# A change to a kernel

A Trainium2 kernel in raw Bass. Each change is traced through the code before it is run; then its result is given, and at the end why.

## The inputs

From the reference program:

~~~python
kernel_name = 'mk_macaron_d1_jaxref_r8_72c62c'
~~~

The reference program's inputs, by name, type and shape:

~~~text
L0_attn_x: float32 [4, 512, 256]
L0_attn_wq_codes: float32 [256, 2048]
L0_attn_wq_scales: float32 [8, 2048]
L0_attn_bq: float32 [2048]
L0_attn_wk_codes: float32 [256, 2048]
L0_attn_wk_scales: float32 [8, 2048]
L0_attn_bk: float32 [2048]
L0_attn_wv_codes: float32 [256, 2048]
L0_attn_wv_scales: float32 [8, 2048]
L0_attn_bv: float32 [2048]
L0_attn_wo_codes: float32 [2048, 256]
L0_attn_wo_scales: float32 [64, 256]
L0_attn_bo: float32 [256]
L0_ffn_router_w: float32 [16, 256]
L0_ffn_gate_w: float32 [16, 256, 128]
L0_ffn_up_w: float32 [16, 256, 128]
L0_ffn_down_w: float32 [16, 128, 256]
L0_ffn_shared_gate_w: float32 [256, 256]
L0_ffn_shared_up_w: float32 [256, 256]
L0_ffn_shared_down_w: float32 [256, 256]
~~~

## The kernel

This version passes the check below. Parts that the changes do not touch are left out, as marked.

~~~python
from contextlib import ExitStack
import concourse.bass as bass
from concourse import mybir
P = 128
F32 = mybir.dt.float32
F32R = mybir.dt.float32r
BF16 = mybir.dt.bfloat16
F16 = mybir.dt.float16
I32 = mybir.dt.int32
U32 = mybir.dt.uint32
ALU = mybir.AluOpType
ACT = mybir.ActivationFunctionType
AX_X = mybir.AxisListType.X
SP_ENGINE = mybir.EngineType.SP
PE_ENGINE = mybir.EngineType.PE
POOL_ENGINE = mybir.EngineType.Pool
B, S, D = 4, 512, 256
NTOK = B * S
NT = NTOK // P
KT = D // P
H, HD = 16, 128
QB = S // P
NE, TOPK, FE, FS = 16, 2, 128, 256
HG = 4
NG = H // HG
UNITS = B * H
LN_EPS = 1e-5
ROOT_SEED = float(0x5F3759DF)
SM_SCALE = float(HD) ** -0.5
P_SCALE = 2.0 ** 15
RUNS = 3
SEG = RUNS * NE
REGION = NTOK + P
SPARE = NE * REGION
XROWS = SPARE + P
FILL = P * NE // P
NR = 48
NPAIR = NR // 2
W_SH = KT * 2 * FS + (FS // P) * D
W_EX = KT * 2 * FE + D
CH = W_EX
SH_CHUNKS = W_SH // CH
NCHUNK = SH_CHUNKS + NE
STAGES = 4
RESULTS = 3
EARLY = (1, 2)
FIRST_PRE = 3
SECOND_PRE = 9
PART = 2 * HD
PARTS_G = 4 * HG
C_ID, C_IOTA, C_S = 0, 128, 144
C_T = C_S + SEG + 1
C_FILL = C_T + 2
C_ROW = C_FILL + 2
WORDS = NR // 4
C_NEED = C_ROW + NPAIR + WORDS
C_N = C_NEED + NPAIR
GROUPS = (1, 3) + 5 * (4,)
FIRST_RUN = 4
assert ((QB - 1) * S * TOPK - NE * (P - 1)) / P > 2 * FIRST_RUN - 1
MOST = 20
assert ((QB - 1) * S * TOPK + NE * (P - 1)) // P <= 2 * MOST
# ... lines 63 to 68 stand in the diff
O_SMALL = O_Z + NE * 2 * W_EX
O_T1 = O_Z + 25600
R_WORDS = O_SMALL + 3072
Y_WORDS = NT * D
O_PM = Y_WORDS
O_RAW = O_PM + QB * S
WORK = O_RAW + 3 * CH
def wait(eng, sem, value):
    if value > 0:
        eng.wait_ge(sem, value)
class Carver:
    def __init__(self, tensor, start=0):
        self.t, self.at = tensor, start
    def cut(self, words):
        a = self.t[:, self.at:self.at + words]
        self.at += words
        return a
class Steps:
    def __init__(self, eng, sem):
        self.eng, self.sem, self.n = eng, sem, 0
    def did(self, ins):
        ins.then_inc(self.sem, 1)
        self.n += 1
    def settle(self):
        self.eng.wait_ge(self.sem, self.n)
    def link(self, ins):
        self.did(ins)
        self.settle()
class Views:
    pass
SEMAPHORES = (
    "cst_in rw_in rw tri b_in bo_in bo bias w_hi w_lo e_in dv av pool_steps "
    "pre_in pre_mul pre_out "
    "rstd0 rstda rstd1 ve0 vea ve1 lnact xn_act0 xn_acta xn_act1 xn_dve0 xn_dvea xn_dve1 xn_pool1 "
    "xt0 xta xt1 xt_hi0 xt_hia xt_hi1 xt_lo0 xt_loa xt_lo1 "
    "lg0 lg1 lg_sb rk_sb l_read0 l_read1 hot0 hot1 e2 rank0 rank1 cnt pos0 pos1 posp "
    "tt row behind need there blank fill0 gpos empty fill1 scat0 scat_3 toff0 toff1 "
    "gu silu h h_hi h_lo dn x_add "
    "r_xt r_xhi r_xlo r_gu r_silu r_h r_ht "
    "r_hhi r_hlo r_dn r_ev comb0 comb1 out "
    "wprep q k v s o y q_hi q_lo k_hi k_lo v_hi v_lo max exp sums rsum p_a p_b cast_pool o_hi o_lo y_add sh_out sh_in"
).split()
def build(nc, t):
    with ExitStack() as ctx:
        def sb(name, shape, dt=F32):
            return ctx.enter_context(nc.sbuf_tensor(name, shape, dt))
        m = Views()
        m.X = sb("X", [P, NT, D])
        with nc.sbuf_tensor("under_sh", [P, O_SH], F32), \
             nc.sbuf_tensor("turned0", [P, 2, 2, 2, QB, P], F16) as turned0, \
             nc.sbuf_tensor("under_1", [P, O_T1 - O_SH - QB * S], F32), \
             nc.sbuf_tensor("turned1", [P, 2, 2, 2, QB, P], F16) as turned1:
            m.turned = (turned0, turned1)
        R = sb("R", [P, R_WORDS], F32R)
        work = sb("work", [P, WORK])
        cst = sb("cst", [P, C_N])
        m.cst = cst
        m.ident = cst[:, C_ID:C_ID + P]
        m.iota = cst[:, C_IOTA:C_IOTA + NE]
        m.tri = sb("tri", [P, P], BF16)
        m.one = sb("one", [P, P], BF16)
        m.stats = sb("stats", [P, QB, 6])
        m.mv = sb("mv", [P, NT, 2])
        m.ln = sb("ln", [P, 2, 4, QB])
        m.rstd = sb("rstd", [P, 2, NT])
        m.rw = sb("rw", [P, KT, 2, NE], F32R)
        m.A = sb("A", [P, NT + 1, NE], BF16)
        m.hot = sb("hot", [P, 2, TOPK, QB, NE])
        m.lg = sb("lg", [P, QB, NE])
        m.top = sb("top", [P, QB, 8])
        m.idx = sb("idx", [P, QB, 8], U32)
        m.dl = sb("dl", [P, 3, NT])
        m.wt = sb("wt", [P, TOPK, NT])
        m.pos = sb("pos", [P, TOPK, NT], I32)
        tab = sb("tab", [P, 2 * SEG + 2 + NE + QB])
        runs = sb("runs", [P, QB * NE + 4 * SEG])
        m.tt = sb("tt", [P, 4])
        m.gpos = sb("gpos", [P, TOPK, NT], I32)
        m.fill = sb("fill", [P, 1], I32)
        m.toff = sb("toff", [1, NPAIR], I32)
        m.words = sb("words", [1, WORDS], I32)
        m.need = sb("need", [1, B * RESULTS], I32)
        m.bias = sb("bias", [P, 3, H])
        soft = sb("soft", [P, 3, QB])
        m.mx, m.sm, m.ri = (soft[:, i, :] for i in range(3))
        m.bank = [ctx.enter_context(nc.psum_tensor(f"bank{i}", [P, 512], F32)) for i in range(8)]
        m.xs_dram = [nc.dram_tensor(f"xs_dram{f}", (XROWS, D), F32, kind="Internal").ap() for f in range(2)]
        m.xs_words = [xs.rearrange("n (d w) -> (n d) w", w=1) for xs in m.xs_dram]
        m.y_tiles = nc.dram_tensor("y_tiles", (NR * P, D), F32, kind="Internal").ap()
        m.sh_dram = nc.dram_tensor("sh_dram", (P, 2 * W_SH), F32, kind="Internal").ap()
        m.w_dram = nc.dram_tensor("w_dram", (NE, P, 2 * W_EX), F32, kind="Internal").ap()
        m.xT = R[:, O_XT:O_SH].rearrange("p (l k n) -> p l k n", l=2, k=KT)
        m.any_rows = [R[:, at:at + NT * D].bitcast(F32) for at in (O_XT, O_Z)]
        m.Wsh = R[:, O_SH:O_Z].rearrange("p (l n) -> p l n", l=2)
        m.sh_words = R[:, O_SH:O_Z].bitcast(F32)
        m.We = R[:, O_Z:O_SMALL].rearrange("p (e l n) -> p e l n", e=NE, l=2)
        c = Carver(R, O_SMALL)
        m.hT = c.cut(2 * 2 * S).rearrange("p (j l n) -> p j l n", j=2, l=2)
        c = Carver(R, O_SMALL)
        m.xsT = c.cut(2 * 2 * 2 * KT * P).rearrange("p (b l j n) -> p b l j n", b=2, l=2, j=2)
        m.hrT = c.cut(2 * 2 * 2 * P).rearrange("p (b l n) -> p b l n", b=2, l=2)
        c = Carver(R, O_Z)
        m.Wv = c.cut(2 * 2 * KT * HG * HD).rearrange("p (g l k n) -> p g l k n", g=2, l=2, k=KT)
        m.V = c.cut(2 * 2 * QB * HG * HD).rearrange("p (i l b n) -> p i l b n", i=2, l=2, b=QB)
        m.Wh = c.cut(HG * 3 * 2 * PART).rearrange("p (h a l n) -> p h a l n", h=HG, a=3, l=2)
        m.qT = c.cut(2 * S).rearrange("p (l n) -> p l n", l=2)
        m.kT = c.cut(2 * S).rearrange("p (l n) -> p l n", l=2)
        m.PT = c.cut(2 * QB * S).rearrange("p (l b n) -> p l b n", l=2, b=QB)
        m.oT = c.cut(2 * S).rearrange("p (l n) -> p l n", l=2)
        assert c.at == O_T1 and O_T1 + QB * S <= R_WORDS and QB * S <= 2 * W_SH
        Yw = work[:, 0:Y_WORDS]
        m.rows = Yw.rearrange("p (t d) -> p t d", t=NT)
        m.sg_later = m.rows[:, NT - 4:NT, :].rearrange("p (j i) d -> p j i d", j=2)
        m.yb = Yw[:, 0:TOPK * QB * D].rearrange("p (b k t d) -> p b k t d", b=1, k=TOPK, t=QB)
        m.yx = R[:, O_Z:O_Z + TOPK * QB * D].bitcast(F32).rearrange("p (k t d) -> p k t d", k=TOPK, t=QB)
        m.xna = Yw[:, TOPK * QB * D:2 * TOPK * QB * D].rearrange("p (b t d) -> p b t d", b=2, t=QB)
        m.pre_raw = Yw[:, 0:2 * W_EX].rearrange("p (b n) -> p b n", b=2)
        m.pre_w = Yw[:, 2 * W_EX:4 * W_EX].rearrange("p (l n) -> p l n", l=2)
        m.bo = Yw[:, 4 * W_EX:4 * W_EX + D]
        Pw = work[:, O_PM:O_RAW]
        m.planes = Pw.bitcast(F16).rearrange("p (q l n) -> p q l n", q=QB, l=2)
        m.tri_one = Pw[:, 0:2 * P]
        m.rwT = Pw[:, 2 * P:2 * P + KT * NE].rearrange("p (k e) -> p k e", k=KT)
        c = Carver(runs)
        m.count = c.cut(QB * NE).rearrange("p (q e) -> p q e", q=QB)
        m.upto = c.cut(SEG).bitcast(I32).rearrange("p (r e) -> p r e", r=RUNS)
        m.length, m.cum, m.ahead = c.cut(SEG), c.cut(SEG), c.cut(SEG)
        c = Carver(tab)
        m.begin, m.shift, m.own, m.skipped = c.cut(SEG + 1), c.cut(SEG), c.cut(NE), c.cut(QB)
        assert CH <= 4 * D
        m.sg_first = Pw[:, 4 * D:4 * D + 2 * S].rearrange("p (j n) -> p j n", j=2)
        c = Carver(Pw)
        m.dnb = c.cut(RESULTS * 2 * D).rearrange("p (b n) -> p b n", b=RESULTS)
        m.hr = c.cut(4 * P).rearrange("p (b j n) -> p b j n", b=2, j=2)
        Rw = work[:, O_RAW:WORK]
        m.stg = [Rw[:, i * CH:(i + 1) * CH] for i in range(3)] + [Pw[:, 0:CH]]
        c = Carver(Rw, 3 * CH - 3 * QB * NE)
        m.lg_sb = c.cut(2 * QB * NE)
        m.rk_sb = c.cut(QB * NE)
        m.hT2 = m.xT[:, :, :, 0:S].rearrange("p l j n -> p j l n")
        m.raw = Rw[:, 0:2 * 4 * PART].rearrange("p (c b n) -> p c b n", c=2, b=4)
        s = {}
        def sem(name):
            s[name] = ctx.enter_context(nc.semaphore(name if len(name) > 2 else f"a_{name}"))
            return s[name]
        for name in SEMAPHORES:
            sem(name)
        m.x_in = [sem(f"x_in{i}") for i in range(QB)]
        m.staged = [sem(f"staged{i}") for i in range(STAGES)]
        m.xs_in = [sem(f"xs_in{i}") for i in range(NT // 2)]
        m.put = [sem(f"put{i}") for i in range(RESULTS)]
        m.y_first = [sem(f"y_first{i}") for i in range(B)]
        m.y_in = [sem(f"y_in{i}") for i in range(B)]
        m.raw_in = [sem(f"raw_in{i}") for i in range(4)]
        m.flipped = [sem(f"flip{h}") for h in range(2)]
        block = ctx.enter_context(nc.Block())
        @block.sync
        def _(sp):
            sync_program(nc, sp, t, m, s)
        @block.gpsimd
        def _(pool):
            pool_program(nc, pool, m, s)
        @block.scalar
        def _(act):
            act_program(nc, act, t, m, s)
        @block.vector
        def _(dve):
            dve_program(nc, dve, m, s)
        @block.tensor
        def _(pe):
            pe_program(nc, pe, m, s)
XS_F = 32 * (NR // NT)
PUT_F = 16 * (NPAIR // RESULTS)
STORE_AT = 11
PART_AT = {13: 0, 15: 1, 17: 2, 19: 3}
COUNT = (2 * QB * NE, 2 * QB * NE + NT * NE)
TABLE = (COUNT[1], COUNT[1] + NPAIR + WORDS)
def chunk_place(m, c):
    if c < SH_CHUNKS:
        return [m.Wsh[:, l, c * CH:(c + 1) * CH] for l in range(2)]
    return [m.We[:, c - SH_CHUNKS, l, :] for l in range(2)]
def shared_banks(f, step):
    return (6, 0) if f == 0 and step < EARLY[0] else (0, 6)
def shared_place(m, f, k):
    if k < 2 * EARLY[f]:
        return m.sg_first[:, k % 2].rearrange("p (i d) -> p i d", i=2)
    return m.sg_later[:, k % 2]
def turned_h(m, f, step):
    return m.hT2 if (f, step) == (1, 1) else m.hT
LANDING = {(0, 0): 0, (0, 2): 2, (0, 3): 3, (1, 0): 0, (1, 1): 1}
def landing(m, f, b, k, i):
    if (f, b) in LANDING:
        q, half = LANDING[f, b], i % 2
        at = q * S + half * D
        return m.xT[:, k, i // 2, at:at + D].bitcast(F32)
    if (f, b) == (1, B - 1):
        return m.yx[:, k, i, :]
    return m.yb[:, 0, k, i, :]
def s_bank(m, qb):
    return m.bank[2 + qb]
def halves(a):
    return a.rearrange("p (i d) -> p i d", i=2)
def batch_of(u):
    return (u // HG) % B
def group_of(u):
    return u // (HG * B)
LATE = {2: ("Ta", 1, 0), 3: ("V", 4), 4: ("V", 6), 6: ("Ta", 2, 0), 7: ("V", 8), 8: ("V", 10),
        10: ("Ta", 3, 0), 11: ("V", 12), 12: ("V", 14),
        55: ("V", 58), 56: ("T1", 0, 0), 57: ("L1", 0), 58: ("V", 61), 59: ("V", 63), 60: ("T1", 1, 0),
        61: ("L1", 1), 63: ("T1", 2, 0)}
END = {2: ("Ta", 1, 1), 3: ("V", 5), 4: ("V", 7), 6: ("Ta", 2, 1), 7: ("V", 9), 8: ("V", 11),
       10: ("Ta", 3, 1), 11: ("V", 13), 12: ("V", 15)}
END.update({t: ("V", t + 3) for t in range(13, 53)})
END.update({53: ("V", 56), 54: ("V", 57), 55: ("V", 59), 56: ("T1", 0, 1), 57: ("V", 60), 58: ("V", 62),
            59: ("R1", 0), 60: ("T1", 1, 1), 62: ("R1", 1), 63: ("T1", 2, 1)})
PERIODS = UNITS + 2
COMBINE = {2: (2, 0), 3: (2, 1), 6: (3, 0), 7: (3, 1)}
STATS = {0: ("a", 1), 4: ("a", 2), 8: ("a", 3), 54: ("1", 0), 58: ("1", 1)}
STATS_END = {61: ("1", 2)}
CHOOSE = {57: 0, 61: 1}
CHOSEN = {59: 0, 62: 1}
RSTD = {u + 1: x for u, x in list(STATS.items()) + list(STATS_END.items())}
def weight_work():
    work = {1: [("o", 0, 0)], 2: [("o", 0, 1)], 3: [("o", 0, 2)], 4: [("o", 0, 3)]}
    for g in range(1, NG):
        first = 16 * g
        for hh in range(HG):
            at = 4 + hh // 2 if g == 1 else first - 8 + hh // 2
            work.setdefault(at, []).append(("v", g, hh))
        for hh in range(HG):
            work.setdefault(first - HG + hh, []).extend([("q", g, hh), ("k", g, hh)])
        for hh in range(HG):
            work.setdefault(first + max(0, hh - 1), []).append(("o", g, hh))
    return work
WEIGHTS_AT = weight_work()
FETCH_LAST = {1: (0, 1, 2), 2: (3, 4, 5), 3: (6, 7)}
BIAS_O = {18: (0,), 19: (1, 2), 20: (3,)}
PRESPLIT = {21: 0, 22: 1, 23: 2, 26: 3, 27: 4, 33: 5, 34: 6, 35: 7, 36: 8, 37: 9, 38: 10, 39: 11, 42: 12, 43: 13,
            49: 14, 50: 15}
assert sorted(PRESPLIT.values()) == list(range(NE))
EMPTY_FROM = 3
def part_of(kind, g, hh):
    return g * PARTS_G + {"v": hh, "q": HG + 2 * hh, "k": HG + 2 * hh + 1, "o": 3 * HG + hh}[kind]
def whole_block(m, u, l, kb):
    return m.turned[u % 2][:, :, :, l, kb, :]
def whole_into(m, l, kb):
    return m.PT[:, l, kb, :].rearrange("p (h q n) -> p h q n", h=2, q=2)
def sync_program(nc, sp, t, m, s):
    def x_load(q):
        sp.dma_start(m.X[:, QB * q:QB * q + QB, :], t["x"][q * S:(q + 1) * S, :]
                     .rearrange("(p t) d -> p t d", p=P)).then_inc(m.x_in[q], 16)
    def chunk(c):
        wait(sp, s["w_lo"], c - STAGES + 1)
        sp.dma_start(m.stg[c % STAGES], t["ffn_w"][:, c * CH:(c + 1) * CH]).then_inc(m.staged[c % STAGES], 16)
    x_load(0)
    x_load(1)
    sp.dma_start(m.cst[:], t["consts"]).then_inc(s["cst_in"], 16)
    sp.dma_start(m.rwT[:], t["router"].rearrange("p (k e) -> p k e", k=KT)).then_inc(s["rw_in"], 16)
    x_load(2)
    sp.dma_start(m.tri_one, t["tri_one"]).then_inc(s["cst_in"], 16)
    chunk(0)
    x_load(3)
    chunk(1)
    chunk(2)
    sp.dma_start(m.bias[:], t["attn_bias"].rearrange("p (a h) -> p a h", a=3)).then_inc(s["b_in"], 16)
    sp.dma_start(m.xs_dram[0][SPARE:XROWS, :], t["empty"][:, 0:D]).then_inc(s["empty"], 16)
    def empty_spare():
        sp.dma_start(m.xs_dram[1][SPARE:XROWS, :], t["empty"][:, 0:D]).then_inc(s["empty"], 16)
    def flip(u, half):
        sp.wait_ge(s["p_a"], QB * u + 2 * half + 2)
        sp.wait_ge(s["p_b"], QB * u + 2 * half + 2)
        wait(sp, s["cast_pool"], 8 * (u - 1))
        sp.dma_start_transpose(m.turned[u % 2][:, half].rearrange("p q l b n -> p (q l b) n"),
                               m.planes[:, 2 * half:2 * half + 2].rearrange("p q l n -> p (q l n)"))\
            .then_inc(m.flipped[half], 16)
    def store(f, p):
        sp.wait_ge(s["r_ev"], NPAIR * f + p + 1)
        if f == 0 and p == FIRST_RUN:
            sp.wait_ge(s["blank"], 16 * BLANKS)
        sp.dma_start(m.y_tiles[2 * p * P:(2 * p + 2) * P, :].rearrange("(j p) d -> p j d", p=P),
                     m.dnb[:, p % RESULTS].rearrange("p (j d) -> p j d", j=2)).then_inc(m.put[p % RESULTS], 16)
    def part(n):
        b = n % 4
        wait(sp, s["wprep"], n - 3)
        sp.dma_start(m.raw[:, :, b, :], t["parts"][n].rearrange("p (c n) -> p c n", c=2)).then_inc(m.raw_in[b], 16)
    def tile_loads(f):
        sp.wait_ge(s[f"toff{f}"], 1)
        sp.wait_ge(s["scat0"], 16 * TOPK * (NT - QB) * (f + 1))
        done = 0
        for group in GROUPS:
            if done == FIRST_RUN:
                sp.wait_ge(s["scat_3"], 16 * TOPK * QB * (f + 1))
                sp.wait_ge(s["empty"], 32 if f else 16)
                sp.wait_ge(s[f"fill{f}"], 16)
            _, words = nc.values_load_multi_w_load_instructions(
                m.toff[0:1, done:done + group], engines=[SP_ENGINE], min_val=0, max_val=(1 << 18) - 1,
                skip_runtime_bounds_check_because="the table ends at the spare tile")
            for p, word in enumerate(words, done):
                places = ((word & 511) * P, (word >> 9) * P)
                for i in (2 * p, 2 * p + 1):
                    if i >= NT:
                        sp.wait_ge(s["r_xt"], NPAIR * f + p - NT // 2 + 1)
                    v = nc.s_assert_within(sp.snap(places[i % 2]), 0, XROWS - P,
                                           skip_runtime_bounds_check_because="the table ends at the spare tile")
                    sp.dma_start(m.rows[:, i % NT, :], m.xs_dram[f][bass.ds(v, P), :]).then_inc(m.xs_in[p % (NT // 2)], 16)
                if p >= STORE_AT:
                    store(f, p - STORE_AT)
                    if f == 0 and p in PART_AT:
                        part(PART_AT[p])
            done += group
        for p in range(NPAIR - STORE_AT, NPAIR):
            store(f, p)
    def presplit(e):
        wait(sp, s["pre_mul"], 2 * (e - 1))
        sp.dma_start(m.pre_raw[:, e % 2, :], t["ffn_w"][:, W_SH + e * W_EX:W_SH + (e + 1) * W_EX])\
            .then_inc(s["pre_in"], 16)
    def presplit_out(e):
        sp.wait_ge(s["pre_mul"], 2 * (e + 1))
        sp.dma_start(m.w_dram[e], m.pre_w.rearrange("p l n -> p (l n)")).then_inc(s["pre_out"], 16)
    sp.wait_ge(s["tri"], 1)
    sp.wait_ge(s["rw"], 2)
    for c in range(3, NCHUNK):
        chunk(c)
    tile_loads(0)
    sp.wait_ge(s["w_lo"], SH_CHUNKS)
    sp.dma_start(m.sh_dram, m.sh_words).then_inc(s["sh_out"], 16)
    for n in range(4, 3 * HG):
        part(n)
    def expert(e):
        sp.dma_start(m.We[:, e].bitcast(F32).rearrange("p l n -> p (l n)"), m.w_dram[e]).then_inc(s["e_in"], 16)
    sp.wait_ge(s["dn"], 2 * QB)
    sp.wait_ge(s["sh_out"], 16)
    for u in range(UNITS):
        flip(u, 0)
        flip(u, 1)
        if u in PRESPLIT:
            presplit_out(PRESPLIT[u])
        for kind, g, hh in WEIGHTS_AT.get(u + 1, ()):
            part(part_of(kind, g, hh))
        if u == 11:
            sp.wait_ge(s["comb0"], B)
            sp.wait_ge(s["xta"], KT * B)
            sp.dma_start(m.bo, t["bo"].broadcast_to([P, D])).then_inc(s["bo_in"], 16)
        if u + 1 in PRESPLIT:
            presplit(PRESPLIT[u + 1])
        if u == EMPTY_FROM:
            empty_spare()
        if u == 51:
            sp.wait_ge(s["pre_out"], 16 * NE)
            sp.wait_ge(s["v"], 48)
            expert(0)
        if u == 60:
            sp.wait_ge(s["v"], 64)
            expert(1)
        if u == 61:
            sp.wait_ge(s["o"], UNITS - 4)
            expert(2)
        if u == 62:
            expert(3)
            expert(4)
    sp.wait_ge(s["cast_pool"], 8 * (UNITS - 1))
    sp.dma_start(m.sh_words, m.sh_dram).then_inc(s["sh_in"], 16)
    sp.wait_ge(s["k"], UNITS)
    sp.wait_ge(s["q"], UNITS)
    sp.wait_ge(s["y"], UNITS - 3)
    expert(8)
    sp.wait_ge(s["s"], 4 * UNITS)
    expert(12)
    sp.wait_ge(s["y"], UNITS - 2)
    expert(9)
    sp.wait_ge(s["o"], UNITS)
    for e in (13, 14, 15, 5, 6, 7):
        expert(e)
    sp.wait_ge(s["y"], UNITS - 1)
    expert(10)
    sp.wait_ge(s["y"], UNITS)
    expert(11)
    tile_loads(1)
    for b in range(B):
        out_v = t["out"][b * S:(b + 1) * S, :].rearrange("(p t) d -> p t d", p=P)
        for h in range(2):
            sp.wait_ge(s["comb1"], 2 * b + h + 1)
            if b == B - 1:
                sp.wait_ge(s["x_add"], 4 * QB - 1 + h)
            n = QB * b + 2 * h
            sp.dma_start(out_v[:, 2 * h:2 * h + 2, :], m.X[:, n:n + 2, :]).then_inc(s["out"], 16)
# ... lines 455 to 469 stand in the diff
            .then_inc((m.y_first, m.y_in)[k][b], 16)
    def stored(f, b):
        if b == 0:
            pool.wait_ge(s["need"], f + 1)
        _, counts = nc.values_load_multi_w_load_instructions(
            m.need[0:1, RESULTS * b:RESULTS * (b + 1)], engines=[POOL_ENGINE], min_val=16, max_val=PUT_F * (f + 1))
        for sem, n in zip(m.put, counts):
            pool.wait_ge(sem, n)
            pool.sem_inc(s["there"], 1)
        pool.wait_ge(s["gpos"], TOPK * B * f + TOPK * (b + 1))
    pool.wait_ge(s["cst_in"], 32)
    for q in range(QB):
        pool.wait_ge(s["xn_act0"], QB * (q + 1) - 2)
        pool.wait_ge(s["xn_dve0"], 2)
        pool.wait_ge(s["pos0"], q + 1)
        to_experts(0, q, 0)
        to_experts(0, q, 1)
    pool.wait_ge(s["behind"], 1)
    pool.wait_ge(s["xt_hi0"], KT * QB)
    nc.gpsimd.indirect_dma_start(
        out=m.xs_words[0], out_offset=bass.IndirectOffsetOnAxis(ap=m.fill[:, 0:1], axis=0),
        in_=m.any_rows[0], in_offset=None).then_inc(s["fill0"], 16)
    st = Steps(pool, s["pool_steps"])
    pool.wait_ge(s["b_in"], 16)
    nc.gpsimd.tensor_scalar(m.bias[:, 0, :], m.bias[:, 0, :], SM_SCALE, None, ALU.mult).then_inc(s["bias"], 1)
    nc.gpsimd.tensor_scalar(m.bias[:, 2, :], m.bias[:, 2, :], P_SCALE, None, ALU.mult).then_inc(s["bias"], 1)
    values = [("v", 0, i) for i in range(HG)]
    others = [(a, 0, i) for i in range(HG) for a in "qk"]
    def scaled(kind, g, hh):
        n = part_of(kind, g, hh)
        pool.wait_ge(m.raw_in[n % 4], 16 * (n // 4 + 1))
        codes, scales = m.raw[:, 0, n % 4, :], m.raw[:, 1, n % 4, :]
        if kind == "q":
            st.link(nc.gpsimd.tensor_scalar(scales, scales, SM_SCALE, None, ALU.mult))
        st.link(nc.gpsimd.tensor_tensor(codes, codes, scales, ALU.mult))
    def halved(kind, g, hh):
        codes = m.raw[:, 0, part_of(kind, g, hh) % 4, :]
        if kind == "v":
            wait(pool, s["v"], 16 * g - 16)
            hi, lo = (m.Wv[:, g % 2, l, :, hh * HD:(hh + 1) * HD] for l in range(2))
            src = codes.rearrange("p (k n) -> p k n", k=KT)
        else:
            hi, lo = (m.Wh[:, hh, "qko".index(kind), l, :] for l in range(2))
            src = codes
            if g > 0:
                pool.wait_ge(s["y" if kind == "o" else kind], 16 * g - 3 + hh)
        st.link(nc.gpsimd.tensor_copy(hi, src))
        nc.gpsimd.tensor_tensor(lo, src, hi.bitcast(F32), ALU.subtract).then_inc(s["wprep"], 1)
    def weights(kind, g, hh):
        scaled(kind, g, hh)
        halved(kind, g, hh)
    def cast(u, l, kb):
        nc.gpsimd.tensor_copy(whole_into(m, l, kb), whole_block(m, u, l, kb)).then_inc(s["cast_pool"], 1)
    def casts(u):
        for half in range(2):
            pool.wait_ge(m.flipped[half], 16 * (u + 1))
        wait(pool, s["o"], u)
        for kb, l in ((0, 0), (0, 1), (1, 0), (1, 1), (2, 0), (2, 1), (3, 0), (3, 1)):
            cast(u, l, kb)
    def presplit(e):
        pool.wait_ge(s["pre_in"], 16 * (e + 1))
        wait(pool, s["pre_out"], 16 * e)
        src = m.pre_raw[:, e % 2, :]
        hi, lo = (m.pre_w[:, l, :].bitcast(F32R) for l in range(2))
        nc.gpsimd.tensor_copy(hi, src).then_inc(s["pre_mul"], 1)
        pool.wait_ge(s["pre_mul"], 2 * e + 1)
        nc.gpsimd.tensor_tensor(lo, src, m.pre_w[:, 0, :], ALU.subtract).then_inc(s["pre_mul"], 1)
    pool.wait_ge(s["blank"], 16 * BLANKS)
    stored(0, 0)
    pool.wait_ge(s["gu"], 2)
    for j in range(TOPK * QB):
        pool.wait_ge(s["r_ev"], SLOW_FROM + j)
        fetch(0, 0, j)
    for value in values:
        scaled(*value)
    pool.wait_ge(s["r_dn"], NPAIR)
    halved(*values[0])
    stored(0, 1)
    pool.wait_ge(s["r_xt"], MOST)
    for j in range(TOPK * QB):
        fetch(0, 1, j)
        if j < HG - 1:
            halved(*values[j + 1])
        else:
            weights(*others[j - HG + 1])
    stored(0, 2)
    pool.wait_ge(s["gu"], 6)
    for j in range(TOPK * QB):
        fetch(0, 2, j)
        if j < HG - 1:
            weights(*others[HG + 1 + j])
    def normalize(q):
        pool.wait_ge(s["rstd1"], q + 1)
        for i in range(QB * q, QB * q + QB):
            nc.gpsimd.tensor_scalar(m.rows[:, i, :], m.X[:, i, :], m.mv[:, i, 0:1], m.rstd[:, 0, i:i + 1],
                                    ALU.subtract, ALU.mult).then_inc(s["xn_pool1"], 1)
        pool.wait_ge(s["xn_pool1"], QB * (q + 1))
    rank = m.rk_sb.rearrange("p (t e) -> p t e", e=NE).unsqueeze(1).broadcast_to([P, TOPK, QB, NE])
    def positions(q):
        g, hot = nc.gpsimd, m.hot[:, q % 2]
        pool.wait_ge(s["rk_sb"], q + 1)
        st.link(g.tensor_tensor(hot, hot, rank, ALU.mult))
        for n in (8, 4, 2, 1):
            st.link(g.tensor_tensor(hot[:, :, :, 0:n], hot[:, :, :, 0:n], hot[:, :, :, n:2 * n], ALU.add))
# ... lines 574 to 579 stand in the diff
    def scatters(q, js):
        for j in js:
            place(q, j // QB, j % QB)
    for t in range(1, UNITS + 1):
        casts(t - 1)
        for part in WEIGHTS_AT.get(t, ()):
            weights(*part)
        if t == 1:
            stored(0, 3)
            pool.wait_ge(s["gu"], 8)
        for j in FETCH_LAST.get(t, ()):
            fetch(0, 3, j)
        for b in BIAS_O.get(t, ()):
            if b == 0:
                pool.wait_ge(s["bo_in"], 16)
            pool.wait_ge(s["y_add"], B)
            xb = m.X[:, QB * b:QB * b + QB, :]
            nc.gpsimd.tensor_tensor(xb, xb, m.bo.unsqueeze(1).broadcast_to([P, QB, D]), ALU.add).then_inc(s["bo"], 1)
        if t in PRESPLIT:
            presplit(PRESPLIT[t])
        if t == 55:
            pool.wait_ge(s["pre_out"], 16 * NE)
            pool.wait_ge(s["bo"], B)
            normalize(0)
        if t == 59:
            normalize(1)
        if t == 60:
            positions(0)
            pool.wait_ge(s["posp"], 1)
            scatters(0, range(2))
        if t == 61:
            scatters(0, range(2, 6))
        if t == 62:
            normalize(2)
            scatters(0, range(6, 8))
        if t == 63:
            positions(1)
            pool.wait_ge(s["posp"], 2)
            scatters(1, range(3))
    scatters(1, range(3, 8))
    pool.wait_ge(s["pos1"], 1)
    to_experts(1, 2, 0)
    to_experts(1, 2, 1)
    pool.wait_ge(s["pos1"], 2)
    pool.wait_ge(s["xn_act1"], 2)
    pool.wait_ge(s["xn_dve1"], 2)
    to_experts(1, 3, 0)
    to_experts(1, 3, 1)
    pool.wait_ge(s["behind"], 2)
    pool.wait_ge(s["e_in"], 16 * NE)
    nc.gpsimd.indirect_dma_start(
        out=m.xs_words[1], out_offset=bass.IndirectOffsetOnAxis(ap=m.fill[:, 0:1], axis=0),
        in_=m.any_rows[1], in_offset=None).then_inc(s["fill1"], 16)
    stored(1, 0)
    pool.wait_ge(s["gu"], 2 * QB + 2)
    for j in range(TOPK * QB):
        pool.wait_ge(s["r_ev"], NPAIR + SLOW_FROM + j)
        fetch(1, 0, j)
    stored(1, 1)
    pool.wait_ge(s["gu"], 2 * QB + 4)
    for j in range(TOPK * QB):
        pool.wait_ge(s["r_ev"], NPAIR + SLOW_FROM + 8 + j // 2)
        fetch(1, 1, j)
    stored(1, 2)
    pool.wait_ge(s["r_xt"], NPAIR + MOST)
    for j in range(TOPK * QB):
        pool.wait_ge(s["r_ev"], NPAIR + SLOW_FROM + 12 + j // 2)
        fetch(1, 2, j)
    stored(1, 3)
    pool.wait_ge(s["r_dn"], 2 * NPAIR)
    for j in range(TOPK * QB):
        pool.wait_ge(s["gu"], 3 * QB + 1 + j // 2)
        fetch(1, 3, j)
def act_program(nc, act, t, m, s):
    X, bank = m.X, m.bank
    lnact = [0]
    def rstd(ph, q):
        ln = m.ln[:, q % 2]
        act.wait_ge(s[f"ve{ph}"], q + 1 - (ph == "a"))
        nc.scalar.activation(ln[:, 1, :], ln[:, 0, :], ACT.Ln).then_inc(s["lnact"], 1)
        lnact[0] += 1
        act.wait_ge(s["lnact"], lnact[0])
        nc.scalar.activation(ln[:, 1, :], ln[:, 1, :], ACT.Exp, scale=-0.5).then_inc(s["lnact"], 1)
# ... lines 663 to 674 left out
    rows_of = lambda q: m.rows[:, QB * q:QB * q + QB, :]
# ... lines 676 to 680 left out
    def shared(f, k):
        act.wait_ge(s["gu"], 2 * QB * f + k + 1)
        wait(act, s["h_lo"], 2 * QB * f + k - 1)
        nc.scalar.activation(shared_place(m, f, k), halves(bank[4 + k % 2][:]), ACT.Silu).then_inc(s["silu"], 1)
    def shared_hi(f, k):
        act.wait_ge(s["h"], 2 * QB * f + k + 1)
        wait(act, s["dn"], 2 * QB * f + 2 * (k // 2))
        nc.scalar.activation(halves(turned_h(m, f, k // 2)[:, k % 2, 0, :]), shared_place(m, f, k), ACT.Copy).then_inc(s["h_hi"], 1)
    def tiles(f):
        for p in range(-1, NPAIR + 2):
            if p + 1 < NPAIR:
                b = (p + 1) % 2
                act.wait_ge(s["r_xt"], NPAIR * f + p + 2)
                wait(act, s["r_gu"], NPAIR * f + p)
# ... lines 695 to 699 left out
            if 0 <= p < NPAIR:
                b = p % 2
                act.wait_ge(s["r_gu"], NPAIR * f + p + 1)
                wait(act, s["r_ht"], NPAIR * f + p - 1)
# ... lines 704 to 707 left out
            if 0 <= p - 1 < NPAIR:
                b = (p - 1) % 2
                act.wait_ge(s["r_ht"], NPAIR * f + p)
                wait(act, s["r_dn"], NPAIR * f + p - 2)
                nc.scalar.activation(m.hrT[:, b, 0, :], bank[4 + b][:, 0:2 * P], ACT.Copy)\
                    .then_inc(s["r_hhi"], 1)
            if 0 <= p - 2:
                b = (p - 2) % RESULTS
                act.wait_ge(s["r_dn"], NPAIR * f + p - 1)
                wait(act, m.put[b], PUT_F * f + 16 * ((p - 2) // RESULTS))
# ... lines 718 to 726 left out
    normalize(0, 0, rows_of(0), (0, 1))
# ... lines 728 to 731 left out
    for r0 in range(2 * FIRST_RUN * P, NR * P, REGION):
        r1 = min(r0 + REGION, NR * P)
        nc.scalar.dma_start(m.y_tiles[r0:r1, :].rearrange("(p a) d -> p (a d)", p=P),
                            t["empty"][:, 0:(r1 - r0) // P * D]).then_inc(s["blank"], 16)
    normalize(0, 1, rows_of(1), range(QB))
# ... lines 737 to 739 left out
    normalize(0, 2, rows_of(2), range(QB))
    xt_his(0, 2, 0)
    rstd(0, 3)
    normalize(0, 3, rows_of(3), range(QB))
# ... lines 744 to 771 left out
    def v_hi(n, bk=0):
        act.wait_ge(s["v"], n + 1)
        wait(act, s["o"], 4 * (n // 4) - 4)
        nc.scalar.activation(m.V[:, n // 4 % 2, 0, n % 4, :], bank[bk][:], ACT.Copy).then_inc(s["v_hi"], 1)
    def qk_hi(bk, dst, name, u, which):
        h = HG * group_of(u) + u % HG
        act.wait_ge(s[name], u + 1)
        wait(act, s["s"], 4 * u)
        nc.scalar.activation(dst[:, 0, :], bank[bk][:], ACT.Identity, bias=m.bias[:, which, h:h + 1],
                             scale=1.0).then_inc(s[f"{name}_hi"], 1)
    def exp_(u, qb):
        act.wait_ge(s["max"], 4 * u + (qb + 1))
        wait(act, s["rsum"], 2 * (u - 1) + qb // 2 + 1)
# ... lines 785 to 791 left out
    def p_a(u, qb):
        act.wait_ge(s["rsum"], 2 * u + qb // 2 + 1)
        wait(act, m.flipped[qb // 2], 16 * u)
        nc.scalar.activation(m.planes[:, qb, 0, :], s_bank(m, qb)[:], ACT.Copy, scale=m.ri[:, qb:qb + 1])\
            .then_inc(s["p_a"], 1)
    def o_hi(u):
        h = HG * group_of(u) + u % HG
        act.wait_ge(s["o"], u + 1)
        wait(act, s["y"], u)
        nc.scalar.activation(m.oT[:, 0, :], bank[1][:], ACT.Identity, bias=m.bias[:, 2, h:h + 1],
                             scale=1.0).then_inc(s["o_hi"], 1)
    def extra(event, bk):
# ... lines 804 to 806 left out
        elif kind in ("Ta", "T1"):
            xt_hi(kind[1], *at, bk)
        elif kind == "L1":
            act.wait_ge(s["lg1"], at[0] + 1)
            wait(act, s["l_read1"], at[0])
            nc.scalar.activation(m.lg_sb, bank[bk][:, 0:2 * QB * NE], ACT.Copy).then_inc(s["lg_sb"], 1)
        else:
            act.wait_ge(s["rank1"], at[0] + 1)
            wait(act, s["posp"], at[0])
# ... lines 816 to 869 left out
    normalize("1", 3, rows_of(3), (2, 3))
# ... lines 871 to 883 left out
def dve_program(nc, dve, m, s):
# ... lines 885 to 914 left out
    def rstd_step(u, step):
# ... lines 916 to 924 left out
        elif step == 1:
            st.settle()
            st.did(v_.tensor_tensor(b, a, r0, ALU.mult))
        elif step == 2:
# ... lines 929 to 962 left out
    iota = m.iota.unsqueeze(1).unsqueeze(1).broadcast_to([P, TOPK, QB, NE])
# ... lines 964 to 975 left out
    def marked(f, q):
# ... lines 977 to 984 left out
        best = m.idx[:, :, 0:TOPK].rearrange("p t k -> p k t").unsqueeze(3).broadcast_to([P, TOPK, QB, NE])
# ... lines 986 to 988 left out
    def positions(f, q, rank):
        hot = m.hot[:, q % 2]
        dve.wait_ge(s[f"rank{f}"], q + 1)
        st.link(v_.tensor_tensor(hot, hot, rank.unsqueeze(1).broadcast_to([P, TOPK, QB, NE]), ALU.mult))
# ... lines 993 to 1006 left out
    def behind():
        st.link(v_.scalar_tensor_tensor(out=m.own, in0=m.iota, scalar=c1[:, C_FILL:C_FILL + 1],
                                        in1=count[:, QB - 1, :], op0=ALU.is_equal, op1=ALU.mult))
        st.link(v_.reduce_sum(m.tt[:, 0:1], m.own, AX_X))
        v_.tensor_scalar(m.fill[:], m.tt[:, 0:1], c1[:, C_FILL + 1:C_FILL + 2], float(D), ALU.add, ALU.mult)\
            .then_inc(s["behind"], 1)
    def shifts():
# ... lines 1014 to 1017 left out
        last = SEG - NE
        st.did(v_.tensor_copy(m.shift[:, 0:1], at[:, 0:1]))
        st.did(v_.tensor_tensor(m.shift[:, 1:NE], at[:, 1:NE], at[:, last:SEG - 1], ALU.subtract))
        st.did(v_.tensor_tensor(m.shift[:, NE:SEG], at[:, NE:SEG], at[:, 0:last], ALU.subtract))
    def needs(f):
# ... lines 1023 to 1034 left out
        st.link(v_.reduce_max(m.tt[:], ends, AX_X))
        over = flat[:, 0:B * NPAIR].rearrange("p (b n) -> p b n", b=B)
        st.link(v_.tensor_tensor(over, m.tt[:].unsqueeze(2).broadcast_to([P, B, NPAIR]),
# ... lines 1038 to 1040 left out
        v_.tensor_scalar(m.need[:], stores[0:1, :], 16.0, float(PUT_F * f), ALU.mult, ALU.add).then_inc(s["need"], 1)
    def in_tiles(f, k, q):
# ... lines 1043 to 1054 left out
        v_.tensor_tensor(m.gpos[:, k, tokens], m.pos[:, k, tokens], m.skipped, ALU.add).then_inc(s["gpos"], 1)
    def tables(f):
        past, off = m.tt[:, 0:1], m.tt[:, 1:2]
# ... lines 1058 to 1070 left out
        st.link(v_.reduce_sum(m.tt[:, 3:4], ahead, AX_X))
        v_.tensor_scalar(off, m.tt[:, 3:4], c1[:, C_T + 1:C_T + 2], float(SPARE), ALU.add, ALU.min)\
            .then_inc(s["tt"], 1)
    def tables_row(f):
        dve.wait_ge(s["row"], f + 1)
# ... lines 1076 to 1102 left out
    def tiles(f):
        for p in range(-1, NPAIR + 1):
# ... lines 1105 to 1124 left out
            if p - 2 in range(B * TOPK):
                in_tiles(f, p % TOPK, (p - 2) // TOPK)
            if p == B * TOPK + 2:
# ... lines 1128 to 1135 left out
    def combine_block(f, b, k, i):
        if i == 0:
            dve.wait_ge((m.y_first, m.y_in)[k][b], 16 * QB * (f + 1))
# ... lines 1139 to 1146 left out
        elif f == 0 and k == 1 and i == QB - 1:
# ... lines 1148 to 1215 left out
    behind()
# ... lines 1217 to 1249 left out
    def max_(u, qb):
        dve.wait_ge(s["s"], 4 * u + (qb + 1))
        wait(dve, s["exp"], 4 * u + qb - 3)
        v_.reduce_max(m.mx[:, qb:qb + 1], s_bank(m, qb)[:], AX_X, negate=True).then_inc(s["max"], 1)
    def rsum(u, half):
# ... lines 1255 to 1257 left out
        wait(dve, s["p_a"], done - 4)
        wait(dve, s["p_b"], done - 4)
        v_.reciprocal(m.ri[:, pair], m.sm[:, pair]).then_inc(s["rsum"], 1)
    def p_b(u, qb):
        dve.wait_ge(s["p_a"], 4 * u + (qb + 1))
        wait(dve, m.flipped[qb // 2], 16 * u)
# ... lines 1264 to 1277 left out
    def extra(event, bk):
# ... lines 1279 to 1281 left out
        elif kind in ("Ta", "T1"):
# ... lines 1283 to 1394 left out
    behind()
# ... lines 1396 to 1416 left out
def product(nc, out, pairs, first=True):
    n = len(pairs)
    for i, (ah, al, bh, bl) in enumerate(pairs):
        nc.tensor.matmul(out, ah, bh, start=(i == 0 and first), stop=False)
        nc.tensor.matmul(out, ah, bl, start=False, stop=False)
        last = nc.tensor.matmul(out, al, bh, start=False, stop=(i == n - 1))
    return last
def pe_program(nc, pe, m, s):
    bank, xT, ident = m.bank, m.xT, m.ident
    def transposed(ph, q, kt, bk, src):
        for i in range(QB):
            last = nc.tensor.transpose(bank[bk][:, i * P:(i + 1) * P], src[:, i, kt * P:(kt + 1) * P], ident)
        last.then_inc(s[f"xt{ph}"], 1)
    rows_of = lambda q: m.rows[:, QB * q:QB * q + QB, :]
    xna = lambda b: m.xna[:, b % 2]
    def logits(f, q, out):
        n = 2 * NE
        for kt in range(KT):
            pe.wait_ge(s[f"xt_lo{f}"], KT * q + kt + 1)
            both, hi = m.rw[:, kt].rearrange("p l e -> p (l e)"), m.rw[:, kt, 0, :]
            for i in range(QB):
# ... lines 1438 to 1441 left out
                if kt > 0:
                    last = nc.tensor.matmul(out[:, i * n:(i + 1) * n], xT[:, 0, kt, tok], both, start=False,
                                            stop=i == QB - 1)
        last.then_inc(s[f"lg{f}"], 1)
# ... lines 1446 to 1456 left out
    def counts(f, out):
        nc.tensor.matmul(out, m.one[:], m.A[:].rearrange("p t e -> p (t e)")[:, NE:(NT + 1) * NE], start=True, stop=True)\
            .then_inc(s["cnt"], 1)
    def tables_row(f):
        pe.wait_ge(s["tt"], f + 1)
        at, row = TABLE[0], m.cst[:, C_ROW:C_ROW + NPAIR + WORDS]
        nc.tensor.matmul(bank[2][0:1, at:at + NPAIR], m.tt[:, 1:2], row[:, 0:NPAIR], start=True, stop=True)
        nc.tensor.matmul(bank[2][0:1, at + NPAIR:TABLE[1]], m.tt[:, 0:1], row[:, NPAIR:], start=True, stop=True)\
            .then_inc(s["row"], 1)
    Wg = [m.Wsh[:, l, 0:W_SH - 2 * D].rearrange("p (k g n) -> p k g n", k=KT, g=2) for l in range(2)]
    Wd = [m.Wsh[:, l, W_SH - 2 * D:W_SH].rearrange("p (j n) -> p j n", j=2) for l in range(2)]
    def gate_up(f, k):
        step, j = k // 2, k % 2
        wait(pe, s["h"], 2 * QB * f + k - 1)
        tok = slice(step * S, (step + 1) * S)
        for g, out in ((0, bank[4 + j]), (1, bank[shared_banks(f, step)[0] + j])):
            last = product(nc, out[:], [(Wg[0][:, kt, g, j * P:(j + 1) * P], Wg[1][:, kt, g, j * P:(j + 1) * P],
                                         xT[:, 0, kt, tok], xT[:, 1, kt, tok]) for kt in range(KT)])
        last.then_inc(s["gu"], 1)
    def down(f, step):
        pe.wait_ge(s["h_lo"], 2 * QB * f + step * 2 + 2)
        h_ = turned_h(m, f, step)
        for i in range(2):
            wait(pe, s["x_add"], 2 * QB * f + 2 * (step - 1) + i + 1)
            for qb in (2 * i, 2 * i + 1):
                tok = slice(qb * P, (qb + 1) * P)
                last = product(nc, bank[shared_banks(f, step)[1] + i][:, (qb % 2) * D:(qb % 2 + 1) * D],
                               [(h_[:, j, 0, tok], h_[:, j, 1, tok], Wd[0][:, j, :], Wd[1][:, j, :])
                                for j in range(2)])
            last.then_inc(s["dn"], 1)
# ... lines 1487 to 1492 left out
    def tiles(f, word):
        def expert(tile):
            return pe.snap((word[tile // 4] >> (6 * (tile % 4))) & (NE - 1), min_val=0, max_val=NE - 1)
        for p in range(-1, NPAIR + 2):
            if p + 1 < NPAIR:
                b = (p + 1) % 2
                wait(pe, s["r_xlo"], NPAIR * f + p)
                if f == 1 and p < 1:
                    pe.wait_ge(s["h"], 2 * QB + p + 4)
                pe.wait_ge(m.xs_in[(p + 1) % (NT // 2)], XS_F * f + 32 * ((p + 1) // (NT // 2) + 1))
                for j in range(2):
                    i = 2 * (p + 1) + j
                    for kt in range(KT):
                        at = (j * KT + kt) * P
                        last = nc.tensor.transpose(bank[b][:, at:at + P], m.rows[:, i % NT, kt * P:(kt + 1) * P], ident)
                last.then_inc(s["r_xt"], 1)
            if 0 <= p < NPAIR:
# ... lines 1510 to 1513 left out
                elif p == 0:
                    pe.wait_ge(s["e_in"], 16 * NE)
                pe.wait_ge(s["r_xlo"], NPAIR * f + p + 1)
                wait(pe, s["r_h"], NPAIR * f + p - 1)
                for j in range(2):
                    gu = [[m.We[:, bass.ds(es[j], 1), l, kt * 2 * FE:(kt + 1) * 2 * FE].rearrange("p a n -> p (a n)")
                           for l in range(2)] for kt in range(KT)]
                    last = product(nc, bank[2 + b][:, j * 2 * FE:(j + 1) * 2 * FE],
                                   [(m.xsT[:, b, 0, j, kt * P:(kt + 1) * P], m.xsT[:, b, 1, j, kt * P:(kt + 1) * P],
                                     gu[kt][0], gu[kt][1]) for kt in range(KT)])
                last.then_inc(s["r_gu"], 1)
                if f == 1 and p == 0:
                    down(1, 1)
            if 0 <= p - 1 < NPAIR:
                b = (p - 1) % 2
                pe.wait_ge(s["r_h"], NPAIR * f + p)
                wait(pe, s["r_hlo"], NPAIR * f + p - 2)
                for j in range(2):
                    last = nc.tensor.transpose(bank[4 + b][:, j * P:(j + 1) * P], m.hr[:, b, j, :], ident)
                last.then_inc(s["r_ht"], 1)
            if 0 <= p - 2:
# ... lines 1535 to 1539 left out
                wait(pe, s["r_ev"], NPAIR * f + p - 3)
                for j in range(2):
                    dw = [m.We[:, bass.ds(es[j], 1), l, KT * 2 * FE:W_EX].rearrange("p a n -> p (a n)")
                          for l in range(2)]
                    last = product(nc, bank[6 + b][:, j * D:(j + 1) * D],
                                   [(m.hrT[:, b, 0, j * P:(j + 1) * P], m.hrT[:, b, 1, j * P:(j + 1) * P],
                                     dw[0], dw[1])])
                last.then_inc(s["r_dn"], 1)
# ... lines 1548 to 1550 left out
    def first(q):
        pe.wait_ge(s["xn_act0"], QB * (q + 1) - 2)
        pe.wait_ge(s["xn_dve0"], 2)
        for kt in range(KT):
            wait(pe, s["xt_lo0"], KT * (q - 1) + kt + 1)
            transposed("0", q, kt, kt, rows_of(q))
    def first_logits(q):
        wait(pe, s["l_read0"], q)
        logits(0, q, L0)
    def first_ranks(q):
        wait(pe, s["pos0"], q)
# ... lines 1562 to 1606 left out
        it, jb = n // 4, n % 4
# ... lines 1608 to 1613 left out
    def scores(u, qb):
        wait(pe, s["p_b"], 4 * (u - 1) + qb + 1)
# ... lines 1616 to 1628 left out
    def out_proj(u):
# ... lines 1630 to 1632 left out
        if hh == 0:
            wait(pe, s["y_add"], u // 4)
# ... lines 1635 to 1642 left out
    def extra(event, bk):
# ... lines 1644 to 1646 left out
        elif kind == "Ta":
# ... lines 1648 to 1650 left out
        elif kind == "T1":
            q, kt = at
            pe.wait_ge(s["xn_pool1"], QB * (q + 1))
            transposed("1", q, kt, bk, rows_of(q))
        elif kind == "L1":
# ... lines 1656 to 1658 left out
    def read(event):
# ... lines 1660 to 1662 left out
        elif kind == "V":
            pe.wait_ge(s["v_lo"], at[0] + 1)
        elif kind in ("Ta", "T1"):
            pe.wait_ge(s["xt_lo" + kind[1]], KT * at[0] + at[1] + 1)
        elif kind == "L1":
# ... lines 1668 to 1698 left out
    for u in range(1, PERIODS):
# ... lines 1700 to 1706 left out
        if u + 1 < UNITS:
            prepared(u + 1)
            wait(pe, s["o_lo"], u - 1)
# ... lines 1710 to 1737 left out
    transposed("1", 3, 0, 2, rows_of(3))
    pe.wait_ge(s["pos1"], 1)
    transposed("1", 3, 1, 3, rows_of(3))
# ... lines 1741 to 1773 left out
def kernel(**inputs):
# ... lines 1775 to 1798 left out
    arrays = {
# ... lines 1800 to 1802 left out
        "empty": np.zeros((P, REGION // P * D), np.float32),
# ... lines 1804 to 1817 left out
~~~

## The check

Each version is built for the chip and then run in the instruction-level simulator with its race detector on. The run must end, and the outputs must be finite and agree with the reference within bounds. A version can fail by a data race, a semaphore race, a deadlock, NaN or inf, wrong values, a read of memory that it has not written, or a refusal by the build. The simulator fills memory that was never written with NaN and refuses most reads of bytes that still belong to an earlier tile. The race detector takes semaphore waits and drains, with what follows from them, as order. Queue order serves between TensorE's matmuls and transposes, except in the row-tile case below; on another engine it does not order a compute instruction's write after an earlier compute instruction's read, whatever the distance. It also counts as data races, when nothing orders them, two engines on one PSUM bank and 32-partition quadrant, reads included; two matmuls from different row tiles of one tiling mode into one bank and quadrant; and two Pool instructions in which different Q7 cores both read or both write the same 16 partitions, the cores being counted from each operand's start partition. A wait on an engine's compute instruction covers its earlier compute instructions. Most reads of SBUF or PSUM bytes last written under another tensor's name are refused, padding included.

## Change 1, to the kernel above

~~~diff
--- before.py
+++ after.py
@@ -63,6 +63,7 @@
 BLANKS = -(-(NR - 2 * FIRST_RUN) * P // REGION)
 COMBINE_AT = {21: (0, 1, 2), 22: (3, 4, 5), 23: (6, 7)}
 SLOW_FROM = 9
+IN_FLIGHT = 4
 O_XT = 0
 O_SH = O_XT + 2 * KT * NTOK
 O_Z = O_SH + 2 * W_SH
@@ -455,15 +456,27 @@
     sp.wait_ge(s["out"], 2 * 16 * B)
 def pool_program(nc, pool, m, s):
     rows_of = lambda q: m.rows[:, QB * q:QB * q + QB, :]
+    def room(f, q, j):
+        early, last = TOPK * (NT - QB), TOPK * QB
+        n = last * q + j - IN_FLIGHT
+        if 0 <= n < early:
+            pool.wait_ge(s["scat0"], 16 * (early * f + n + 1))
+        elif n >= early:
+            pool.wait_ge(s["scat_3"], 16 * (last * f + n - early + 1))
     def to_experts(f, q, k):
         for i in range(QB):
             n = QB * q + i
+            room(f, q, QB * k + i)
             nc.gpsimd.indirect_dma_start(
                 out=m.xs_dram[f], out_offset=bass.IndirectOffsetOnAxis(ap=m.pos[:, k, n:n + 1], axis=0),
                 in_=rows_of(q)[:, i, :], in_offset=None).then_inc(s["scat0" if q < QB - 1 else "scat_3"], 16)
     def fetch(f, b, j):
         k, i = j // QB, j % QB
         n = QB * b + i
+        if k == 1:
+            pool.wait_ge(m.y_first[b], 16 * QB * f + 16 * (i + 1))
+        elif b > 0:
+            pool.wait_ge(m.y_in[b - 1], 16 * QB * f + 16 * (i + 1))
         nc.gpsimd.indirect_dma_start(
             out=landing(m, f, b, k, i), out_offset=None, in_=m.y_tiles,
             in_offset=bass.IndirectOffsetOnAxis(ap=m.gpos[:, k, n:n + 1], axis=0))\
@@ -574,6 +587,7 @@
         g.tensor_copy(m.pos[:, :, QB * q:QB * q + QB], hot[:, :, :, 0]).then_inc(s["posp"], 1)
     def place(q, k, i):
         n = QB * q + i
+        room(1, q, QB * k + i)
         nc.gpsimd.indirect_dma_start(
             out=m.xs_dram[1], out_offset=bass.IndirectOffsetOnAxis(ap=m.pos[:, k, n:n + 1], axis=0),
             in_=rows_of(q)[:, i, :], in_offset=None).then_inc(s["scat0" if q < QB - 1 else "scat_3"], 16)
~~~

### Trace

1. The diff, hunk by hunk.
- Hunk 1 adds the constant `IN_FLIGHT = 4`.
- Hunk 2a adds `room(f, q, j)`, a Pool wait on `scat0` or `scat_3`, called before each indirect DMA of `to_experts`, whose data operands stay as they were.
- Hunk 2b adds to `fetch` a Pool wait on `y_first[b]` when `k == 1`, or on `y_in[b - 1]` when `k == 0` and `b > 0`.
- Hunk 3 calls `room(1, q, QB * k + i)` in `place`. No buffer, bank or shape changes anywhere. All the additions are waits on the Pool queue.

2. Constants. QB = 4, NT = 16 and TOPK = 2, so `early = 2 * 12 = 24` and `last = 8`. The scatters of one phase are numbered `8 * q + j`, 0 to 31. Numbers 0 to 23 increment `scat0`, because `q < QB - 1`, and 24 to 31 increment `scat_3`. Each increments by 16.

3. Does any `room` wait ask for more than has been issued? First trips, f = 0, q = 0: j = 0..3 give n = -4..-1, and neither branch is taken. j = 4 gives n = 0 and waits for `scat0 >= 16`, with DMAs 0..3 issued (64 possible). Middle, q = 2, j = 3: n = 15, value 256, with 19 issued (304). q = 3, j = 0: n = 20, value 336, with all 24 issued. q = 3, j = 3: n = 23, value 384. q = 3, j = 4: n = 24, so `scat_3 >= 16` with four of that semaphore issued. Last, j = 7: n = 27, `scat_3 >= 64` with seven issued. Every value is reachable from DMAs already on the queue.

4. The same for f = 1. `place` passes `QB * k + i`. `scatters(q, js)` calls it with `j // QB, j % QB`, so the number is j again. The order is q = 0 with ranges 0..1, 2..5 and 6..7, then q = 1 with 0..2 and 3..7, then `to_experts(1, 2, ...)` and `to_experts(1, 3, ...)`. That is ascending. q = 0, j = 4 waits for `scat0 >= 16 * (24 + 0 + 1) = 400`; 24 + 4 DMAs are issued, 448 in all. q = 3, j = 4 waits for `scat_3 >= 16 * (8 + 1) = 144` of 192. No deadlock comes from `room`.

5. The `fetch` waits and reachability. f = 0, b = 0, j = 4: k = 1, i = 0, `y_first[0] >= 16`, with four DMAs on `y_first[0]` issued. j = 7: `>= 64`. b = 1, j = 0: k = 0, `y_in[0] >= 16`, with four issued on `y_in[0]`. f = 1, b = 3, j = 7: `y_first[3] >= 64 + 64 = 128`, and eight were issued over both phases. For b = 0, k = 0 there is no wait, so index `b - 1` never becomes -1. Again all are reachable, and these DMAs depend on nothing later in the Pool queue once issued. The deadlock question closes.

6. Which increments can meet each wait? The intent is that at most four DMAs are outstanding. For j = 4 at f = 0, q = 0, the queue holds scatters 0, 1, 2 and 3, all with `.then_inc(s["scat0"...], 16)`. `pool.wait_ge(s["scat0"], 16 * (early * f + n + 1))` with n = 0 asks for 16. Is scatter 0 the only one that can supply it? No wait orders scatter 0's completion before that of 1, 2 or 3. Between issues 0 to 3 within one `to_experts(0, 0, 0)` call there is no wait on a completion. The Trainium skill's DMA page says that nothing orders DMAs across the 16 engines, and that when two in-flight DMAs share one semaphore a threshold for the earlier one can be filled by the later one's engine increments; it asks for one semaphore per in-flight slot. So the 16 can come from scatter 1, or from a mixture of all four.

7. Could the steady state narrow that to one possibility? At j = 5 the wait is for 32 with scatters 0..4 issued (80 possible). Each later wait has four scatters issued and one fewer than that required beyond it: at n the value is 16(n + 1), and n + 4 DMAs are issued. Three extra DMAs can always contribute. With increments that nothing orders, as here, only waits that equal the total issued are unambiguous: in the first phase q = 3, j = 3, with 384 of 384 on `scat0`. The remainder are ambiguous on every schedule, since they depend on issue structure and not on timing.

8. `fetch` gives the same picture. At j = 4 of any b, `y_first[b] >= 16 * QB * f + 16` stands against four unordered gathers issued at j = 0..3. `fetch(0, 0, j)` in the loop is preceded by `pool.wait_ge(s["r_ev"], SLOW_FROM + j)`, which spaces out issues but waits on ScalarE or VectorE evacuations and not on an earlier gather, so it orders no completion. At b = 2, j = 0, `y_in[1] >= 16` has four gathers that can meet it.

9. How do the printed lines use these semaphores otherwise? `tile_loads` waits for `16 * TOPK * (NT - QB) * (f + 1)` = 384 or 768 on `scat0`. The 384 is met only by all of phase 0, provided that phase 1 has not started; phase 1 scatters follow `positions(0)` at t = 60. `scat_3` is awaited at 128 or 256. `combine_block` waits for `16 * QB * (f + 1)`, the full total of four gathers. Elsewhere `x_in`, `staged`, `raw_in` and `put` are lists of semaphores, one per slot in flight. Intermediate thresholds on `scat0`, `scat_3`, `y_first` and `y_in` therefore first appear with this change.

10. Data effects. No new access exists, and no wait was removed or lowered. `rows_of(q)` is still read by the scatters under the same guards, `m.pos` and `m.gpos` likewise. The final consumers keep full counts. A throttle passed early lets a fifth DMA be outstanding, which corrupts nothing by itself. So values, NaN, unwritten reads and data races all stay as before. New names: `room` is defined before `to_experts` and is visible to `place` in the same function; its operands are Python integers. The build has nothing to refuse.

11. Weighing. The counts are exact and reachable, so a hang is unlikely, and results would be right. What remains is that a wait at 16(n + 1) can be met by increments of different unordered DMAs, which the check counts as a semaphore race even when no data hangs on the wait. The first met is at f = 0, q = 0, k = 1, i = 0, on `scat0 >= 16` with four scatters in flight. The residual chance of a pass is that Pool-queue DMA completions are taken as ordered by the detector, which no line supports. The forecast is a semaphore race.

Verdict before the run: it fails with a semaphore race (chance of passing: 12 in 100).

### Result

The version failed with a semaphore race.

~~~text
SemaphoreRace: Pool (I-2011) waits for semaphore $165 scat0 >= 16, which can be met by Pool (I-1999) (incremented it to 16) and also by Pool (I-2008) (incremented it to 64): on hardware the wait may pass after either.
~~~

## Trying a fix

Step 6 found it: Pool's wait I-2011 is n = 0's `scat0 >= 16`; I-1999 and I-2008 (count 64) are unordered scatters. Steps 7 and 8 extend it to `scat_3`, `y_first`, `y_in`. Throttles need full issued totals, hence batches of four; slot semaphores would disturb consumers.

~~~diff
--- before.py
+++ after.py
@@ -459,9 +459,11 @@
     def room(f, q, j):
         early, last = TOPK * (NT - QB), TOPK * QB
-        n = last * q + j - IN_FLIGHT
-        if 0 <= n < early:
-            pool.wait_ge(s["scat0"], 16 * (early * f + n + 1))
-        elif n >= early:
-            pool.wait_ge(s["scat_3"], 16 * (last * f + n - early + 1))
+        n = last * q + j
+        if n % IN_FLIGHT:
+            return
+        if 0 < n <= early:
+            pool.wait_ge(s["scat0"], 16 * (early * f + n))
+        elif n > early:
+            pool.wait_ge(s["scat_3"], 16 * (last * f + n - early))
     def to_experts(f, q, k):
         for i in range(QB):
@@ -474,8 +476,8 @@
         k, i = j // QB, j % QB
         n = QB * b + i
-        if k == 1:
-            pool.wait_ge(m.y_first[b], 16 * QB * f + 16 * (i + 1))
-        elif b > 0:
-            pool.wait_ge(m.y_in[b - 1], 16 * QB * f + 16 * (i + 1))
+        if k == 1 and i == 0:
+            pool.wait_ge(m.y_first[b], 16 * QB * (f + 1))
+        elif i == 0 and b > 0:
+            pool.wait_ge(m.y_in[b - 1], 16 * QB * (f + 1))
         nc.gpsimd.indirect_dma_start(
             out=landing(m, f, b, k, i), out_offset=None, in_=m.y_tiles,
~~~

Each throttle wait now equals everything issued on its semaphore: 64, 128, up to 384 on `scat0`, 64 on `scat_3`, and 64 on `y_first` and `y_in`, with the phase 1 totals above them. Every increment is needed, and the next one is issued after the wait. At most four stay outstanding within a run of scatters or fetches. The new risk is a miscounted total that never arrives; the recount finds none, and no semaphore is added. Chance of passing: 93 in 100.

The patched version passed the check.

The run confirms that waits at full issued totals pass the check; it did not test the `room` and `fetch` hunks apart, and the patched version was not run on a chip. The patch cures the fault and keeps the limit of four. It gives up the sliding window: a fifth DMA now waits for all four before it, not for one. Printed lines show no other place to mend.

## Why change 1 failed

Among DMAs' increments, one that a wait for at least a count did not count must be ordered after the wait or after the counted ones; the message applies that rule. Before the change, the printed waits on these semaphores asked for full totals.

On a chip the failing wait really can pass before scatter 0 lands, so the limit does not promise what it says. No printed data access depends on it: by the code results are unharmed (not run).

The trace in hindsight. The forecast was right, and step 6 decided it.

Step 7 is false in "Three extra DMAs can always contribute". Its "n + 4 DMAs are issued" holds for the scatters of both semaphores together, not for `scat0` alone once q = 3 has begun, and its value 16(n + 1) holds only for `scat0` in the first phase. At f = 0, q = 3, j = 1 the wait is 352 with 24 scatters (384) issued on `scat0`, so two extra; at j = 2 it is 368, one extra; at j = 3 it is 384, none, as the same step then says.

The result settles the doubt left in step 11: the detector does not take these Pool-queue DMA completions as ordered. The case of step 8, the `fetch` waits, is not in the message; the patched version keeps such waits only at full totals. Step 8's remark on which engine raises `r_ev` rests on left-out lines.

To carry over. When a change adds a wait meant to limit DMAs in flight, compare its threshold with the total that DMAs already issued can bring to that semaphore; if the threshold is lower and an increment beyond it is not ordered after the counted ones, raise it to that total, or give each slot in flight its own semaphore.
